# A change to a kernel

A Trainium2 kernel in Tile for eight cores. Each change is traced through the code before it is run; then its result is given, and at the end why.

## The inputs

From the reference program:

~~~python
kernel_name = 'mk_adj_resnorm_d2_adj_r2_16832d'
~~~

The reference program's inputs, by name, type and shape, before any split over the cores:

~~~text
x: bfloat16 [8, 1024, 64]
adj: bfloat16 [1024, 1024]
L0_gnn_H: bfloat16 [1024, 64]
L0_gnn_W: bfloat16 [64, 64]
L0_gnn_W_ind: bfloat16 [64, 64]
L0_gnn_a_node: bfloat16 [64]
L0_gnn_a_gn: bfloat16 [64]
L0_gnn_a_ge: bfloat16 [64]
L0_gnn_fcW: bfloat16 [64, 128]
L0_gnn_fcb: bfloat16 [128]
L0_gnn_av: bfloat16 [128]
L1_gnn_Wh: bfloat16 [8, 64, 128]
L1_gnn_bh: bfloat16 [8, 128]
L1_gnn_W_out: bfloat16 [1024, 64]
L1_gnn_b_out: bfloat16 [64]
~~~

## The kernel

This version passes the check below. Parts that the changes do not touch are left out, as marked.

~~~python
from concourse import mybir
import concourse.bass as bass
F32 = mybir.dt.float32
BF = mybir.dt.bfloat16
U16 = mybir.dt.uint16
I16 = mybir.dt.int16
ALU = mybir.AluOpType
ACT = mybir.ActivationFunctionType
AX = mybir.AxisListType
N = 1024
T = 8
F = 64
E = 64
NHEAD = 8
HID = 128
NPAIR = 6
EPS = 1e-5
BIG = 2.0 ** 100
def input_shard_spec():
    return {"x": (("core_a", "core_b", "hbm"), None, None)}
def kernel(tc, ins, outs):
    nc = tc.nc
# ... lines 23 to 25 left out
    with contextlib.ExitStack() as es:
        cp = es.enter_context(tc.sbuf_pool(name="const", bufs=1))
        l0 = contextlib.ExitStack()
        lp = l0.enter_context(tc.sbuf_pool(name="l0", bufs=1))
        wp = l0.enter_context(tc.sbuf_pool(name="l0work", bufs=2))
        p0 = l0.enter_context(tc.psum_pool(name="p0", bufs=1))
        def big(dt=F32):
            return p0.tile([128, N], dt, name="S", bufs=2)
        def bank(shape=(128, 512), dt=F32):
            return p0.tile(list(shape), dt, name="b", bufs=2)
        def turned():
            return p0.tile([128, N], BF, name="t", bufs=2)
        ok = cp.tile([128, NHEAD + 6, T], F32, name="ok")
        mine = cp.tile([128, T * 64], BF, name="mine")
        every = [cp.tile([128, 8, T * 32], BF, name=f"every{c}") for c in range(2)]
        ld, la = nc.sync.dma_start, nc.scalar.dma_start
        Hn = lp.tile([128, T, E], BF, name="Hn")
        ld(out=Hn[:], in_=ins["L0_gnn_H"][:, :].rearrange("(p t) e -> p t e", t=T))
        xn = lp.tile([128, T, F], BF, name="xn")
        la(out=xn[:], in_=ins["x"][0, :, :].rearrange("(p t) f -> p t f", t=T))
        WW = lp.tile([64, 128], BF, name="WW")
        ld(out=WW[:, 0:64], in_=ins["L0_gnn_W"][:, :])
        r3 = lp.tile([3, 64], BF, name="r3")
# ... lines 49 to 51 left out
        adjT = cp.tile([128, T, N], BF, name="adjT")
# ... lines 53 to 55 left out
        r2 = lp.tile([2, HID], BF, name="r2")
        ld(out=r2[0:1, :], in_=ins["L0_gnn_fcb"][:].rearrange("(o p) -> o p", o=1))
        ld(out=r2[1:2, :], in_=ins["L0_gnn_av"][:].rearrange("(o p) -> o p", o=1))
        fcW = cp.tile([64, HID], BF, name="fcW")
        ld(out=fcW[:], in_=ins["L0_gnn_fcW"][:, :])
        WhP = cp.tile([128, 4, HID], BF, name="WhP")
        for a in range(2):
            ld(out=WhP[64 * a:64 * a + 64, :, :], in_=ins["L1_gnn_Wh"][a::2, :, :].rearrange("j f d -> f j d"))
        bhr = cp.tile([NHEAD, HID], BF, name="bhr")
        ld(out=bhr[:], in_=ins["L1_gnn_bh"][:, :])
        Wo = cp.tile([128, NHEAD, 64], BF, name="Wo")
        ld(out=Wo[:], in_=ins["L1_gnn_W_out"][:, :].rearrange("(h d) c -> d h c", d=128))
        bo = cp.tile([128, 64], BF, name="bo")
        ld(out=bo[:], in_=ins["L1_gnn_b_out"][:].partition_broadcast(128))
        ident = cp.tile([128, 128], BF, name="ident")
# ... lines 71 to 73 left out
        nident = cp.tile([128, 128], BF, name="nident")
        g.tensor_scalar(out=nident[:], in0=ident[:], scalar1=-BIG, scalar2=None, op0=ALU.mult)
        iok = lp.tile([128, 512], I16, name="iok")
        g.iota(iok[:], pattern=[[1, 512]], base=0, channel_multiplier=0)
        stri = lp.tile([128, 128], BF, name="stri")
# ... lines 79 to 81 left out
        p1 = lp.tile([128, 1], F32, name="p1")
        g.iota(p1[:], pattern=[[0, 1]], base=1, channel_multiplier=1, allow_small_or_imprecise_dtypes=True)
        r0 = lp.tile([128, T + 1], F32, name="r0")
        v.memset(r0[:], 0.0)
        zer = lp.tile([128, T * E], BF, name="zer")
        v.memset(zer[:], 0.0)
        ones = cp.tile([128, 128], BF, name="ones")
        v.memset(ones[:], 1.0)
        neg1 = lp.tile([128, 1], F32, name="neg1")
        g.memset(neg1[:], -1.0)
        eps = cp.tile([128, 1], F32, name="eps")
        g.memset(eps[:], EPS)
        warm = cp.tile([128, 1], F32, name="warm")
        def warm_table(func, after):
            s.activation(out=warm[:], in_=after, func=func)
        hn = cp.tile([128, T, 65], BF, name="hn")
        g.memset(hn[:, :, 64:65], 1.0)
        xin = lp.tile([128, T, 65], BF, name="xin")
        xa = cp.tile([128, T, 65], BF, name="xa")
        g.memset(xa[:, :, 64:65], 1.0)
        selD = cp.tile([128, 4, 128], BF, name="selD")
# ... lines 103 to 106 left out
        sel = cp.tile([128, 4], BF, name="sel")
# ... lines 108 to 111 left out
        YT = cp.tile([128, NHEAD, N], BF, name="YT")
# ... lines 113 to 115 left out
        def bankb():
            return bank((128, N), BF)
        def transposes(dst, src_of_t, rows, r0=0):
            for t in range(T):
                pe.transpose(dst[r0:r0 + rows, t * 128:(t + 1) * 128], src_of_t(t), ident[:])
        def halves(ps, c):
            return ps[:].rearrange("p (q c) -> p q c", q=2)[:, :, 0:4 * c].rearrange("p q (t f) -> p q t f", t=4)
        def by_half(ap):
            return ap.rearrange("p (q t) f -> p q t f", q=2)
        m1 = lp.tile([128, T * E], BF, name="m1")
        v.tensor_scalar(out=m1[:], in0=Hn[:].rearrange("p t e -> p (t e)"), scalar1=0.0, scalar2=None, op0=ALU.is_gt)
        negn = lp.tile([128, T, E], BF, name="negn")
        v.tensor_scalar(out=negn[:].rearrange("p t e -> p (t e)"), in0=m1[:], scalar1=1.0, scalar2=BIG, op0=ALU.subtract, op1=ALU.mult)
        cs = lp.tile([128, T, E], F32, name="cs")
        v.tensor_tensor_scan(out=cs[:].rearrange("p t e -> p (t e)"), data0=m1[:], data1=zer[:], initial=0.0, op0=ALU.add, op1=ALU.add)
        v.tensor_copy(out=r0[:, 1:T + 1], in_=cs[:, :, E - 1])
        deg = lp.tile([128, T], BF, name="deg")
        v.tensor_tensor(out=deg[:], in0=r0[:, 1:T + 1], in1=r0[:, 0:T], op=ALU.subtract)
        ps = bank()
        pe.matmul(ps[:, 0:T], lhsT=stri[:], rhs=deg[:], start=True, stop=True)
        hd = lp.tile([128, T], F32, name="hd")
        v.tensor_scalar(out=hd[:], in0=deg[:], scalar1=0.5, scalar2=-0.5, op0=ALU.mult, op1=ALU.add)
        cen = lp.tile([128, T], F32, name="cen")
        v.scalar_tensor_tensor(out=cen[:], in0=ps[:, 0:T], scalar=-1.0, in1=hd[:], op0=ALU.mult, op1=ALU.subtract)
        pad = lp.tile([128, T], F32, name="pad")
        v.tensor_tensor(out=pad[:], in0=ps[:, 0:T], in1=r0[:, 0:T], op=ALU.subtract)
        ps = bankb()
        transposes(ps, lambda t: xn[:, t, :], 64)
        xT = lp.tile([64, N], BF, name="xT")
        s.copy(out=xT[:], in_=ps[0:64, :])
        xTn = lp.tile([64, N], BF, name="xTn")
        s.copy(out=xTn[:].rearrange("f (p t) -> f t p", t=T), in_=ps[0:64, :].rearrange("f (t p) -> f t p", t=T))
        ps = bankb()
        pe.transpose(ps[0:64, 0:64], WW[:, 0:64], ident[0:64, 0:64])
        pe.transpose(ps[0:64, 64:67], r3[:], ident[0:3, 0:3])
        WT = cp.tile([64, 67], BF, name="WT")
        s.copy(out=WT[:], in_=ps[0:64, 0:67])
        ps = bank()
        pe.matmul(ps[0:64, 0:2], lhsT=WT[:, 0:64], rhs=WT[:, 64:66], start=True, stop=True)
        W3 = lp.tile([64, 66], BF, name="W3")
        g.tensor_copy(out=W3[:, 0:64], in_=WW[:, 0:64])
        s.copy(out=W3[:, 64:66], in_=ps[0:64, 0:2])
        ps = big()
# ... lines 159 to 161 left out
        ps = bank()
        for t in range(T):
            pe.matmul(ps[:, t * 64:(t + 1) * 64], lhsT=xTn[:, t * 128:(t + 1) * 128], rhs=WW[:, 64:128], start=(t == 0), stop=True, skip_group_check=True)
        s.copy(out=xin[:, :, 0:64], in_=ps[:].rearrange("p (t f) -> p t f", t=T))
        sl = lp.tile([128, T], F32, name="sl")
        v.tensor_copy(out=sl[:].rearrange("p (q t) -> p q t", q=2), in_=hp[:, :, :, 64])
        v.scalar_tensor_tensor(out=sl[:], in0=sl[:], scalar=0.2, in1=sl[:], op0=ALU.mult, op1=ALU.max)
        lg = lp.tile([128, T, E], F32, name="lg")
        v.tensor_tensor(out=lg[:], in0=negn[:], in1=sl[:].unsqueeze(2).to_broadcast([128, T, E]), op=ALU.add)
        mt = lp.tile([128, E], BF, name="mt")
        v.tensor_reduce(out=mt[:], in_=lg[:].rearrange("p t e -> p e t"), axis=AX.X, op=ALU.max)
        s.copy(out=by_half(hn[:, :, 0:64]), in_=hp[:, :, :, 0:64])
        tn = cp.tile([128, T, 4], BF, name="tn")
        v.tensor_copy(out=by_half(tn[:, :, 2:3]), in_=hp[:, :, :, 65:66])
        v.tensor_tensor(out=by_half(tn[:, :, 3:4]), in0=hp[:, :, :, 65:66], in1=by_half(tn[:, :, 2:3]), op=ALU.subtract)
        ps = bankb()
        pe.transpose(ps[0:64, 0:128], mt[:], ident[:])
        mx = lp.tile([64, 1], F32, name="mx")
        v.tensor_reduce(out=mx[:], in_=ps[0:64, 0:128], axis=AX.X, op=ALU.max)
        dg = lp.tile([64, 64], BF, name="dg")
        v.tensor_scalar(out=dg[:], in0=ident[0:64, 0:64], scalar1=mx[:], scalar2=None, op0=ALU.mult)
        ps = bank()
# ... lines 184 to 186 left out
        al = lp.tile([128, T, E], BF, name="al")
        s.activation(out=al[:], in_=lg[:], func=ACT.Exp)
        ps = bank()
# ... lines 190 to 192 left out
        rZe = lp.tile([128, 1], F32, name="rZe")
        v.reciprocal(out=rZe[:], in_=ps[:, 64:65])
        agg = cp.tile([128, 64], BF, name="agg")
        v.tensor_scalar(out=agg[:], in0=ps[:, 0:64], scalar1=rZe[:], scalar2=None, op0=ALU.mult)
        ps = bankb()
        pe.transpose(ps[0:64, 0:128], agg[:], ident[:])
        agT = cp.tile([64, 128], BF, name="agT")
# ... lines 200 to 202 left out
        fcbav = cp.tile([128, 2], F32, name="fcbav")
        s.copy(out=fcbav[:], in_=ps2[:, 0:2])
        fcb16 = cp.tile([128, 2], BF, name="fcb16")
        s.copy(out=fcb16[:], in_=ps2[:, 0:2])
        avr = lp.tile([128, 128], BF, name="avr")
        g.tensor_copy(out=avr[:], in_=fcbav[:, 1:2].to_broadcast([128, 128]))
        ea = lp.tile([64, 64], F32, name="ea")
        s.activation(out=ea[:], in_=agT[:, 0:64], func=ACT.Exp)
        v.tensor_scalar(out=ea[:], in0=ea[:], scalar1=1.0, scalar2=-1.0, op0=ALU.min, op1=ALU.add)
        heT = lp.tile([64, 2, 64], BF, name="heT")
        v.tensor_tensor(out=heT[:], in0=ea[:].unsqueeze(1).to_broadcast([64, 2, 64]), in1=agT[:].rearrange("p (a e) -> p a e", a=2), op=ALU.max)
        ps = bank()
        pe.matmul(ps[:, 0:128], lhsT=fcW[:], rhs=heT[:].rearrange("p a e -> p (a e)"), start=True, stop=True)
        the = lp.tile([128, 128], BF, name="the")
        s.activation(out=the[:], in_=ps[:, 0:128], func=ACT.Tanh, bias=fcbav[:, 0:1])
        ps = bank()
# ... lines 219 to 221 left out
        te = lp.tile([128, 2, 2], BF, name="te")
        v.tensor_copy(out=te[:, :, 0], in_=ps[:, 64:66])
        v.tensor_tensor(out=te[:, :, 1], in0=ps[:, 64:66], in1=te[:, :, 0], op=ALU.subtract)
        l2 = cp.tile([128, T, E], F32, name="l2")
        v.tensor_tensor(out=l2[:], in0=negn[:], in1=ps[:, 0:64].unsqueeze(1).to_broadcast([128, T, E]), op=ALU.add)
        m2 = cp.tile([128, T], F32, name="m2")
# ... lines 228 to 230 left out
        def blockdiag(name, src, c, scale=1.0, bias=0.0):
            bd = lp.tile([128, 2, c], BF, name=name)
            g.memset(bd[:], 0.0)
            for a in range(2):
                g.tensor_scalar(out=bd[64 * a:64 * a + 64, a, :], in0=src[64 * a:64 * a + 64, :], scalar1=scale, scalar2=bias,
                                op0=ALU.mult, op1=ALU.add)
            return bd
# ... lines 238 to 240 left out
        NQ = 4 * T
        v.tensor_scalar(out=ok[:, NHEAD + 1, :], in0=deg[:], scalar1=1.0, scalar2=None, op0=ALU.is_ge)
        room = lp.tile([128, T], F32, name="room")
        v.tensor_tensor(out=room[:], in0=hd[:], in1=cen[:], op=ALU.subtract)
        v.tensor_scalar(out=ok[:, NHEAD + 2, :], in0=room[:], scalar1=511.0, scalar2=None, op0=ALU.is_le)
        SEL = lp.tile([128, T, 512], BF, name="SEL")
        for t in range(T):
            ab = wp.tile([128, 512], BF, name="ab")
            s.activation(out=ab[:], in_=iok[:], func=ACT.Abs, bias=cen[:, t:t + 1])
            v.tensor_scalar(out=SEL[:, t, :], in0=ab[:], scalar1=hd[:, t:t + 1], scalar2=None, op0=ALU.is_le)
        SNT = lp.tile([128, NQ, 128], BF, name="SNT")
# ... lines 252 to 254 left out
        ipv = halves(ip, 65)
# ... lines 256 to 261 left out
        pm = lp.tile([128, 4, T, E], BF, name="pm")
        for j in range(4):
            v.tensor_scalar(out=pm[:, j, :, :], in0=cs[:], scalar1=-128.0 * j, scalar2=None, op0=ALU.add)
        SET = lp.tile([128, NQ, E], BF, name="SET")
# ... lines 266 to 271 left out
        SEE = lp.tile([128, NQ // 2, 128], BF, name="SEE")
# ... lines 273 to 278 left out
        def gather_n(dst, q, rhs, start, stop):
            pe.matmul(dst, lhsT=SEL[:, q // 4, (q % 4) * 128:(q % 4 + 1) * 128], rhs=rhs, start=start, stop=stop, skip_group_check=True)
        def gather_e(dst, q, table, start, stop):
            pe.matmul(dst, lhsT=SEE[:, q // 2, :], rhs=table[:], start=start, stop=stop, skip_group_check=True)
        mask = cp.tile([128, T, N], BF, name="mask")
        ps = bank()
        pe.matmul(ps[:, 0:1], lhsT=fcW[:], rhs=ones[0:64, 0:1], start=True, stop=True)
        fcb2 = cp.tile([128, 2], F32, name="fcb2")
        g.tensor_copy(out=fcb2[:, 0:1], in_=fcbav[:, 0:1])
        v.tensor_tensor(out=fcb2[:, 1:2], in0=fcbav[:, 0:1], in1=ps[:, 0:1], op=ALU.subtract)
        rdg = lp.tile([128, 2, 2, 4], F32, name="rdg")
        pr = cp.tile([128, 2, T, 64], BF, name="pr")
        prT = lp.tile([64, 2, N], BF, name="prT")
        c2 = cp.tile([128, 2, T], F32, name="c2")
        def pair_score(k, src, slot_t, slot_f, slot_s):
            v.reciprocal(out=rdg[:, k, :, :], in_=rdg[:, k, :, :])
            pt_ = slot_t()
            pf = slot_f()
            sc = slot_s()
            th = wp.tile([128, N], BF, name="th")
            for c in range(2):
                v.tensor_tensor(out=pr[:, k, 4 * c:4 * c + 4, :], in0=src[:, c, :, 0:64], in1=rdg[:, k, c, :].unsqueeze(2).to_broadcast([128, 4, 64]), op=ALU.mult)
                for t in range(4 * c, 4 * c + 4):
                    pe.transpose(pt_[0:64, t * 128:(t + 1) * 128], pr[:, k, t, :], ident[:])
                cs_ = slice(c * 512, (c + 1) * 512)
                (v.tensor_copy if k else s.copy)(out=prT[:, k, cs_], in_=pt_[0:64, cs_])
                pe.matmul(pf[:, cs_], lhsT=fcW[:], rhs=prT[:, k, cs_], start=True, stop=True)
                s.activation(out=th[:, cs_], in_=pf[:, cs_], func=ACT.Tanh, bias=fcb2[:, k:k + 1])
            for t in range(T):
                pe.matmul(sc[:, t:t + 1], lhsT=th[:, t * 128:(t + 1) * 128], rhs=fcb16[:, 1:2], start=(t == 0), stop=(t == T - 1), skip_group_check=True)
            return sc
        v.tensor_scalar(out=rdg[:, 0, :, :], in0=ipv[:, :, :, 64], scalar1=1.0, scalar2=None, op0=ALU.max)
        sc = pair_score(0, ipv, lambda: big()[:].bitcast(BF), big, lambda: big()[:, 0:T])
        v.tensor_copy(out=c2[:, 0, :], in_=sc[:, 0:T])
        xi = cp.tile([128, T, 64], F32, name="xi")
        g.tensor_tensor(out=xi[:], in0=xn[:], in1=pr[:, 0, :, :], op=ALU.add)
        wps = bank((128, NQ, 4))
        for q in range(0, NQ, 2):
            for k in range(2):
                gather_n(wps[:, q + k, :], q + k, tn[:, q // 4, :], q + k == 0, False)
            gather_e(wps[:, q:q + 2, :], q, bte, False, q == NQ - 2)
        wl = lp.tile([128, NQ, 4], F32, name="wl")
        v.tensor_copy(out=wl[:], in_=wps[:])
        wb = lp.tile([128, NQ, 2], F32, name="wb")
        wlv = wl[:].rearrange("p q (a b) -> p q a b", a=2)
        v.tensor_tensor(out=wb[:], in0=wlv[:, :, :, 0], in1=wlv[:, :, :, 1], op=ALU.add)
        be = lp.tile([128, NQ], F32, name="be")
        s.activation(out=be[:], in_=wb[:, :, 1], func=ACT.Tanh, scale=0.5)
        w = lp.tile([128, NQ], F32, name="w")
        s.activation(out=w[:], in_=wb[:, :, 0], func=ACT.Exp)
        v.tensor_scalar(out=be[:], in0=be[:], scalar1=0.5, scalar2=0.5, op0=ALU.mult, op1=ALU.add)
        WU = lp.tile([128, NQ, 65], BF, name="WU")
        g.tensor_copy(out=WU[:, :, 64], in_=w[:])
        gp = big()
        gpv = halves(gp, 65)
        CH = 8
        for q0 in range(0, NQ, CH):
            d = bank((128, CH, 64))
            z = turned()[:].bitcast(F32).rearrange("p (k f) -> p k f", k=CH)
            for k in range(0, CH, 2):
                for kk in range(2):
                    gather_n(d[:, k + kk, :], q0 + k + kk, hn[:, (q0 + k) // 4, 0:64], k + kk == 0, False)
                gather_e(d[:, k:k + 2, :], q0 + k, baggm, False, k == CH - 2)
            for k in range(0, CH, 2):
                gather_e(z[:, k:k + 2, :], q0 + k, bagp, k == 0, False)
            tt = wp.tile([128, CH, 64], BF, name="tt")
            v.tensor_tensor(out=tt[:], in0=d[:], in1=be[:, q0:q0 + CH].unsqueeze(2).to_broadcast([128, CH, 64]), op=ALU.mult)
            pe.matmul(z.rearrange("p a f -> p (a f)"), lhsT=ident[:], rhs=tt[:].rearrange("p a f -> p (a f)"), start=False, stop=True, skip_group_check=True)
            ez = wp.tile([128, CH, 64], BF, name="ez")
            s.activation(out=ez[:], in_=z, func=ACT.Exp, bias=neg1[:])
            u = wp.tile([128, CH, 64], BF, name="u")
            v.scalar_tensor_tensor(out=u[:], in0=ez[:], scalar=1.0, in1=z, op0=ALU.min, op1=ALU.max)
            g.tensor_tensor(out=WU[:, q0:q0 + CH, 0:64], in0=u[:], in1=w[:, q0:q0 + CH].unsqueeze(2).to_broadcast([128, CH, 64]), op=ALU.mult)
            for q in range(q0, q0 + CH):
                t = q // 4
                pe.matmul(gpv[:, t // 4, t % 4, :], lhsT=SNT[:, q, :], rhs=WU[:, q, :], start=(q % 16 == 0), stop=(q % 4 == 3), skip_group_check=True)
        acol = cp.tile([128, 2, T], F32, name="acol")
        junk2 = cp.tile([128, N], BF, name="junk2")
        def column(name, src, value):
            col = cp.tile([128, 1], F32, name=name)
            v.tensor_scalar(out=col[:], in0=src, scalar1=0.0, scalar2=value, op0=ALU.mult, op1=ALU.add)
            return col
        def count_ones(i, one):
            v.tensor_scalar(out=junk2[:], in0=adjT[:, i, :], scalar1=one[:], scalar2=None, op0=ALU.is_equal, op1=ALU.add, accum_out=acol[:, 0, i:i + 1])
        one = column("one0", wb[:, 0, 0:1], 1.0)
        for i in range(4):
            count_ones(i, one)
        ps = bankb()
        for j in range(4):
            pe.transpose(ps[:, j * 128:(j + 1) * 128], WhP[:, j, :], ident[:])
        pe.transpose(ps[:, 512:512 + NHEAD], bhr[:], ident[0:NHEAD, 0:NHEAD])
        WhT = cp.tile([128, NHEAD, 64], BF, name="WhT")
        s.copy(out=WhT[:].rearrange("p h f -> p (h f)"), in_=ps[:, 0:512])
        bhT = cp.tile([128, NHEAD], F32, name="bhT")
        v.tensor_copy(out=bhT[:], in_=ps[:, 512:512 + NHEAD])
        bhb = cp.tile([128, NHEAD, 128], BF, name="bhb")
        s.copy(out=bhb[:], in_=bhT[:].unsqueeze(2).to_broadcast([128, NHEAD, 128]))
        ps = bank()
        for h in range(NHEAD):
            pe.matmul(ps[0:64, h * 64:(h + 1) * 64], lhsT=WhT[:, h, :], rhs=WhT[:, h, :], start=True, stop=True)
        G = cp.tile([64, NHEAD, 64], BF, name="G")
        s.copy(out=G[:], in_=ps[0:64, :].rearrange("p (h f) -> p h f", h=NHEAD))
        ps = bank()
        for j in range(4):
            pe.matmul(ps[:, j * 128:(j + 1) * 128], lhsT=WhT[:, 2 * j:2 * j + 2, :].rearrange("p a f -> p (a f)"),
                      rhs=Wo[:, 2 * j:2 * j + 2, :].rearrange("p a f -> p (a f)"), start=True, stop=True)
        WWP = cp.tile([128, 4, 64], BF, name="WWP")
# ... lines 386 to 388 left out
        ps = bank()
        for h in range(NHEAD):
            pe.matmul(ps[:, 0:64], lhsT=bhb[:, h, :], rhs=Wo[:, h, :], start=(h == 0), stop=(h == NHEAD - 1))
        bWo = cp.tile([128, 64], F32, name="bWo")
        s.activation(out=bWo[:], in_=ps[:, 0:64], func=ACT.Copy, scale=0.01)
        v.tensor_copy(out=rdg[:, 1, :, :], in_=gpv[:, :, :, 64])
        sc = pair_score(1, gpv, bankb, big, lambda: bank())
        dif = lp.tile([128, T, 64], F32, name="dif")
        v.scalar_tensor_tensor(out=dif[:], in0=pr[:, 1, :, :], scalar=-1.0, in1=pr[:, 0, :, :], op0=ALU.add, op1=ALU.subtract)
        cg = lp.tile([128, T], F32, name="cg")
        v.tensor_tensor(out=cg[:], in0=sc[:, 0:T], in1=c2[:, 0, :], op=ALU.subtract)
        s.activation(out=cg[:], in_=cg[:], func=ACT.Tanh, scale=0.5)
        v.tensor_scalar(out=cg[:], in0=cg[:], scalar1=0.5, scalar2=0.5, op0=ALU.mult, op1=ALU.add)
        warm_table(ACT.Sqrt, cg[:, 0:1])
        v.tensor_tensor(out=dif[:], in0=dif[:], in1=cg[:].unsqueeze(2).to_broadcast([128, T, 64]), op=ALU.mult)
        v.tensor_tensor(out=dif[:], in0=dif[:], in1=xi[:], op=ALU.add)
        def layernorm(src, wp):
            st = wp.tile([128, T, 6], F32, name="lnst")
            mv = wp.tile([128, T, 2], F32, name="lnmv")
            for t in range(T):
                v.bn_stats(out=st[:, t, :], in_=src[:, t, :])
            for t in range(T):
                v.bn_aggr(out=mv[:, t, :], in_=st[:, t, :])
            rs = wp.tile([128, T], F32, name="lnrs")
            s.activation(out=rs[:], in_=mv[:, :, 1], func=ACT.Sqrt, bias=eps[:])
            v.reciprocal(out=rs[:], in_=rs[:])
            return mv, rs
        def normed(eng, dst, src, mv, rs, dup=1):
            for t in range(T):
                eng.tensor_scalar(out=dst(t), in0=src[:, t:t + 1, :].to_broadcast([128, dup, 64]), scalar1=mv[:, t, 0:1], scalar2=rs[:, t:t + 1],
                                  op0=ALU.subtract, op1=ALU.mult)
        xd = cp.tile([128, T, 2, 64], BF, name="xd")
        mv, rs = layernorm(dif, lp)
        g.tensor_scalar(out=ok[:, NHEAD + 3, :], in0=mv[:, :, 1], scalar1=0.0, scalar2=None, op0=ALU.is_gt)
        nb = lp.tile([128, T], F32, name="nb")
# ... lines 424 to 438 left out
        def big(dt=F32):
            return psS.tile([128, N], dt, name="S")
        def acc():
            return psA.tile([128, N], F32, name="A")
        pb = tail.enter_context(tc.sbuf_pool(name="ptile", bufs=1, reuse_waits="tile"))
        rZ = cp.tile([128, NHEAD + 1, T], F32, name="rZ")
        pe_order = tail.enter_context(tc.manual_schedule(engines={mybir.EngineType.PE, mybir.EngineType.Pool}))
        warm_table(ACT.Exp, xd[:, T - 1, 0, 0:1])
        XD = pb.tile([128, N], BF, name="XD")
        XE = [pb.tile([128, N], BF, name=f"xe{k}") for k in range(2)]
        XO = [pb.tile([128, N], BF, name=f"xo{k}") for k in range(2)]
        HC = [slice(0, 512), slice(512, 1024)]
        def natural(ap):
            return ap.rearrange("f (p t) -> f t p", t=T)
        def ours(ap):
            return ap.rearrange("f (t p) -> f t p", t=T)
        y0 = big()
        D0 = acc()
        pd0 = pb.tile([128, N], BF, name="pd0")
        XDn = XD[:].rearrange("f (p t) -> f t p", t=T)
        for c in range(2):
            ps = big(BF)
            for t in range(4 * c, 4 * c + 4):
                pe.transpose(ps[:, t * 128:(t + 1) * 128], xd[:, t, :, :].rearrange("p a f -> p (a f)"), ident[:])
            v.tensor_copy(out=XDn[:, 4 * c:4 * c + 4, :], in_=ps[:, HC[c]].rearrange("f (t p) -> f t p", t=4))
            s.copy(out=XE[0][0:64, HC[c]], in_=ps[0:64, HC[c]])
            v.tensor_copy(out=XO[0][64:128, HC[c]], in_=ps[64:128, HC[c]])
        g.tensor_copy(out=XE[1][0:64, :], in_=XE[0][0:64, :])
        g.tensor_copy(out=XO[1][64:128, :], in_=XO[0][64:128, :])
        for c in range(2):
            pe.matmul(y0[:, HC[c]], lhsT=G[:, 0:2, :].rearrange("p a f -> p (a f)"), rhs=XD[0:64, HC[c]], start=True, stop=True)
            v.tensor_tensor(out=pd0[:, HC[c]], in0=y0[:, HC[c]], in1=XD[:, HC[c]], op=ALU.mult)
        for c in (1, 0):
            s.copy(out=YT[0:64, 0, HC[c]], in_=y0[0:64, HC[c]])
        for c in range(2):
            pe.matmul(D0[:, HC[c]], lhsT=selD[:, 0, :], rhs=pd0[:, HC[c]], start=True, stop=True)
            s.copy(out=ours(XE[0][64:128, :])[:, :, 64 * c:64 * c + 64], in_=D0[64:128, HC[c]].rearrange("f (p t) -> f t p", t=T))
        def products(j, by_act=False):
            ps = big()
            for c in range(2):
                pe.matmul(ps[:, c * 512:(c + 1) * 512], lhsT=G[:, 2 * j:2 * j + 2, :].rearrange("p a f -> p (a f)"),
                          rhs=XD[0:64, c * 512:(c + 1) * 512], start=True, stop=True)
            pd = pb.tile([128, N], BF, name=f"pd{j}")
            ys = wp.tile([128, N], BF, name="ys")
            (s.copy if by_act else v.tensor_copy)(out=ys[:], in_=ps[:])
            v.tensor_tensor(out=pd[:], in0=ys[:], in1=XD[:], op=ALU.mult)
            g.tensor_copy(out=YT[0:64, 2 * j, :], in_=ys[0:64, :])
            g.tensor_copy(out=YT[64:128, 2 * j + 1, :], in_=ys[64:128, :])
            return pd
        pds = [pd0]
        def shift_rows(pairs, Dp):
            for c in range(2):
                for j in pairs:
                    pe.matmul(Dp[:, HC[c]], lhsT=selD[:, j, :], rhs=pds[j][:, HC[c]], start=(j == pairs[0]), stop=(j == pairs[-1]))
            v.tensor_copy(out=ours(XE[1][64:128, :]), in_=natural(Dp[64:128, :]))
            v.tensor_copy(out=ours(XO[1][0:64, :]), in_=natural(Dp[0:64, :]))
        def first_odd():
            s.copy(out=YT[64:128, 1, :], in_=y0[64:128, :])
            v.tensor_copy(out=ours(XO[0][0:64, :]), in_=natural(D0[0:64, :]))
        STEPS = NHEAD * T
        LAG = 4
        pts = {}
        zcol = column("zcol", xd[:, 0, 0, 0:1], 0.0)
        def make_mask(i):
            v.tensor_scalar(out=mask[:, i, :], in0=adjT[:, i, :], scalar1=zcol[:], scalar2=None, op0=ALU.is_equal, op1=ALU.add, accum_out=acol[:, 1, i:i + 1])
# ... lines 504 to 506 left out
        def view(av):
            return av[:].rearrange("p (q c) -> p q c", q=2)[:, :, 0:260].rearrange("p q (t f) -> p q t f", t=4)
        def av_mm(avv, pt, vals, i):
            for t in range(T):
                pe.matmul(avv[:, t // 4, t % 4, :], lhsT=pt[:, t * 128:(t + 1) * 128], rhs=vals[:, i, :],
                          start=(i == 0 and t % 4 == 0), stop=(i == T - 1), skip_group_check=True)
        def s_mm(lhs, rhs, K, i, stop=True):
            sp = big()
            for c in range(2):
                cs = slice(c * 512, (c + 1) * 512)
                pe.matmul(sp[:, cs], lhsT=lhs[0:K, i * 128:(i + 1) * 128], rhs=rhs[0:K, cs], start=True, stop=stop)
            return sp
        def head_S(k):
            h, i = divmod(k, T)
            sp = s_mm(YT[:, h, :], (XO if h % 2 else XE)[0 if h < 2 else 1], 128, i)
            ex = pb.tile([128, N], BF, name="ex", bufs=4)
            s.activation(out=ex[:], in_=sp[:], func=ACT.Exp)
            pt = pb.tile([128, N], BF, name="pt", bufs=LAG + 4)
            (g if i in (2, 6) and h < NHEAD - 1 or i == 2 else v).tensor_tensor(out=pt[:], in0=ex[:], in1=adjT[:, i, :], op=ALU.mult)
            pts[k] = pt
        def normalised(avv, col, dst):
            v.reciprocal(out=rZ[:, col, :].rearrange("p (q t) -> p q t", q=2), in_=avv[:, :, :, 64])
            v.tensor_tensor(out=dst, in0=avv[:, :, :, 0:64],
                            in1=rZ[:, col, :].rearrange("p (q t) -> p q t", q=2).unsqueeze(3).to_broadcast([128, 2, 4, 64]), op=ALU.mult)
        avas, cats = {}, {}
        def turn(j, split=False):
            an = ans[j]
            avas[j] = pb.tile([128, N], BF, name=f"ava{j}")
            if not split:
                nc.sync.dma_start_transpose(out=avas[j][:].rearrange("p (t n) -> p t n", t=T), in_=an[:].rearrange("p q t a f -> p (q t a f)"))
                return
            ps = big(BF)
            transposes(ps, lambda t: an[:, t // 4, t % 4, :, :].rearrange("p a f -> p (a f)"), 128)
            s.copy(out=avas[j][:, 0:512], in_=ps[:, 0:512])
            v.tensor_copy(out=avas[j][:, 512:1024], in_=ps[:, 512:1024])
        def project(h, by_act=False):
            j, a = h // 2, h % 2
            u = big()
            for c in range(2):
                cs = slice(c * 512, (c + 1) * 512)
                pe.matmul(u[:, cs], lhsT=WhP[64 * a:64 * a + 64, j, :], rhs=avas[j][64 * a:64 * a + 64, cs], start=True, stop=True)
            cats[h] = pb.tile([128, N], BF, name=f"cat{h}")
            if by_act:
                s.activation(out=cats[h][:], in_=u[:], func=ACT.Relu, bias=bhT[:, h:h + 1])
            else:
                v.tensor_scalar(out=cats[h][:], in0=u[:], scalar1=bhT[:, h:h + 1], scalar2=0.0, op0=ALU.add, op1=ALU.max)
        def prefetch_out():
            g.memset(h2v[:, :, 64:65], 1.0)
            g.memset(Y2[64:128, :], 1.0)
        h2v = pb.tile([128, T, 65], BF, name="h2v")
        Y2 = pb.tile([128, N], BF, name="Y2")
        due = {}
        for m in range(STEPS):
            due.setdefault(m + LAG + {0: 2, 1: 1, 2: 1}.get(m % T, 0), []).append(m)
        extra = {1: [first_odd], 4: [lambda: pds.append(products(1))], 7: [lambda: pds.append(products(2))], 10: [lambda: pds.append(products(3, True))], 13: [lambda: shift_rows((1, 2, 3), big())]}
        for i in range(T):
            extra.setdefault(T * min(i + 2, T - 1) + (5 if i < 6 else 2), []).append(lambda i=i: make_mask(i))
        extra.setdefault(T + 6, []).append(prefetch_out)
        for j in range(3):
            k0 = (2 * j + 2) * T + LAG
            extra.setdefault(k0, []).append(lambda j=j: turn(j))
            extra.setdefault(k0 + T - 2, []).append(lambda j=j: project(2 * j))
            extra.setdefault(k0 + T + 3, []).append(lambda j=j: project(2 * j + 1))
        for k in range(STEPS + LAG + 3):
            if k < STEPS:
                head_S(k)
            for f in extra.get(k, []):
                f()
            for m in due.get(k, []):
# ... lines 576 to 579 left out
                if i == T - 1:
                    if h % 2 == 0:
                        ans[h // 2] = wp.tile([128, 2, 4, 2, 64], BF, name="an")
# ... lines 583 to 585 left out
        def houts(lhs, rhs, last=False):
            for t in range(T):
                pe.matmul(hout[:, t, :], lhsT=lhs[:, t * 128:(t + 1) * 128], rhs=rhs, start=first[0], stop=last, skip_group_check=True)
                first[0] = False
# ... lines 590 to 600 left out
        h2a = pb.tile([128, T, 67], BF, name="h2a")
        v.scalar_tensor_tensor(out=h2a[:, :, 0:64], in0=hout, scalar=0.99, in1=bWo[:].unsqueeze(1).to_broadcast([128, T, 64]),
                               op0=ALU.mult, op1=ALU.add)
        for i in range(T):
            nc.sync.dma_start(out=h2v[:, i, 0:64], in_=h2a[16 * i:16 * i + 16, :, 0:64])
        junk = acc()
        def keep_warm(n):
            for _ in range(n):
                pe.matmul(junk[:, 0:512], lhsT=ident[:], rhs=XE[0][:, 0:512], start=True, stop=True, skip_group_check=True)
        keep_warm(4)
        X2 = pb.tile([66, N], BF, name="X2")
        hT = [big(BF), big(BF)]
        for c in range(2):
            for t in range(4 * c, 4 * c + 4):
                pe.transpose(hT[c][0:64, t * 128:(t + 1) * 128], h2a[:, t, 0:64], ident[:])
        keep_warm(8)
        sq = wp.tile([128, T, 64], F32, name="lnsq")
        s.activation(out=sq[:], in_=h2a[:, :, 0:64], func=ACT.Square)
        D2 = pb.tile([128, T], F32, name="D2")
        v.tensor_reduce(out=D2[:], in_=sq[:], axis=AX.X, op=ALU.add, negate=True)
        v.tensor_copy(out=h2a[:, :, 64], in_=D2[:])
        g.tensor_scalar(out=ok[:, NHEAD + 4, :], in0=D2[:], scalar1=0.0, scalar2=None, op0=ALU.is_lt)
        v.tensor_tensor(out=h2a[:, :, 65], in0=D2[:], in1=h2a[:, :, 64], op=ALU.subtract)
        ps = big(BF)
        transposes(ps, lambda t: h2a[:, t, 64:66], 2, 64)
        v.tensor_copy(out=X2[64:66, :], in_=ps[64:66, :])
        Y2v = Y2[0:64, :].rearrange("f (p t) -> f t p", t=T)
# ... lines 628 to 634 left out
        def out_S(i):
            by_pe = i % 2 == 1
            sp = s_mm(Y2, X2, 66, i, not by_pe)
            pt = pb.tile([128, N], BF, name="pt", bufs=LAG + 4)
# ... lines 639 to 643 left out
            else:
                lm = wp.tile([128, N], F32, name="lm")
# ... lines 646 to 657 left out
        res = pb.tile([128, T, 64], F32, name="res")
        pos = pb.tile([128, T, 64], F32, name="pos")
# ... lines 660 to 662 left out
        st = pb.tile([128, T, 6], F32, name="st")
        mv = pb.tile([128, T, 2], F32, name="mv")
        rs = pb.tile([128, T], F32, name="rs")
        nb = pb.tile([128, T], F32, name="nb")
        HT = [slice(0, 4), slice(4, 8)]
# ... lines 668 to 688 left out
        seen = pb.tile([128, T], F32, name="seen")
        g.tensor_tensor(out=seen[:], in0=acol[:, 0, :], in1=acol[:, 1, :], op=ALU.add)
        g.tensor_scalar(out=ok[:, NHEAD + 5, :], in0=seen[:], scalar1=float(N), scalar2=None, op0=ALU.is_ge)
        in_range = pb.tile([128, NHEAD + 1, T], F32, name="in_range")
# ... lines 693 to 695 left out
        okb = pb.tile([128, (NHEAD + 6) * T], BF, name="okb")
# ... lines 697 to 699 left out
        total = pb.tile([1, 2], F32, name="total")
        s.activation(out=pos[0:1, :, :].rearrange("p t f -> p (t f)")[:, 0:(NHEAD + 6) * T], in_=cnt[0:1, 0:(NHEAD + 6) * T], func=ACT.Copy, accum_out=total[:, 0:1])
        slow = cp.tile([1, 1], mybir.dt.int32, name="slow")
        g.tensor_scalar(out=slow[:], in0=total[:, 0:1], scalar1=128.0 * (NHEAD + 6) * T, scalar2=None, op0=ALU.is_lt)
        def general():
            with tc.sbuf_pool(name="gen", bufs=1) as fb, tc.sbuf_pool(name="genwork", bufs=2) as fw, tc.psum_pool(name="genp", bufs=2) as fp:
                def wide(dt=F32):
                    return fp.tile([128, N], dt, name="wide")
                def small(dt=F32):
                    return fp.tile([128, 512], dt, name="small")
                adjn = fb.tile([128, T, N], BF, name="adjn")
                nc.sync.dma_start(out=adjn[:], in_=ins["adj"][:, :].rearrange("(p t) m -> p t m", t=T))
                bhB = fb.tile([128, NHEAD * HID], BF, name="bhB")
                nc.sync.dma_start(out=bhB[:], in_=ins["L1_gnn_bh"][:, :].rearrange("h d -> (h d)").partition_broadcast(128))
                aggB = fb.tile([128, E, 64], BF, name="aggB")
# ... lines 715 to 722 left out
                aeB = fb.tile([128, 64], F32, name="aeB")
                v.tensor_copy(out=aeB[:], in_=ps[:, 0:64])
                hg = fb.tile([128, T], F32, name="hg")
                v.tensor_tensor(out=hg[:], in0=tn[:, :, 2], in1=tn[:, :, 3], op=ALU.add)
                v.tensor_scalar(out=hg[:], in0=hg[:], scalar1=0.5, scalar2=None, op0=ALU.mult)
                z = fb.tile([128, E, 64], F32, name="z")
                ez = fb.tile([128, E, 64], F32, name="ez")
                gs = fb.tile([128, T, 64], F32, name="gs")
                for t in range(T):
                    be = fw.tile([128, E], F32, name="be")
                    s.activation(out=be[:], in_=aeB[:], func=ACT.Tanh, scale=0.5, bias=hg[:, t:t + 1])
                    v.tensor_scalar(out=be[:], in0=be[:], scalar1=0.5, scalar2=0.5, op0=ALU.mult, op1=ALU.add)
                    cf = fw.tile([128, E], F32, name="cf")
                    zc = fw.tile([128, 1], F32, name="zc")
# ... lines 737 to 750 left out
                gT = fb.tile([64, N], BF, name="gT")
                v.tensor_copy(out=gT[:], in_=ps[0:64, :])
                ps = wide()
                th = fb.tile([128, N], BF, name="th")
# ... lines 755 to 760 left out
                cg = fb.tile([128, T], F32, name="cg")
# ... lines 762 to 767 left out
                y = fb.tile([128, T, 2, 64], BF, name="y")
                mv, rs = layernorm(gs, fb)
                normed(v, lambda t: y[:, t, :, :], gs, mv, rs, dup=2)
                def both_orders(name, src_of_t, rows):
                    ps = wide(BF)
                    transposes(ps, src_of_t, rows)
                    q_ = fb.tile([rows, N], BF, name=name + "q")
                    n_ = fb.tile([rows, N], BF, name=name + "n")
                    v.tensor_copy(out=q_[:], in_=ps[0:rows, :])
                    v.tensor_copy(out=n_[:].rearrange("f (p t) -> f t p", t=T), in_=ps[0:rows, :].rearrange("f (t p) -> f t p", t=T))
                    return q_, n_
                def gat(hq, hk, vals, t, width):
# ... lines 780 to 782 left out
                    sm = fw.tile([128, N], F32, name="sm")
                    v.tensor_tensor(out=sm[:], in0=ps[:], in1=adjn[:, t, :], op=ALU.mult)
                    eq = fw.tile([128, N], F32, name="eq")
                    v.tensor_scalar(out=eq[:], in0=sm[:], scalar1=0.0, scalar2=-1e16, op0=ALU.is_equal, op1=ALU.mult)
                    v.tensor_tensor(out=sm[:], in0=sm[:], in1=eq[:], op=ALU.add)
                    nm = fw.tile([128, 2], F32, name="nm")
                    v.tensor_reduce(out=nm[:, 0:1], in_=sm[:], axis=AX.X, op=ALU.max, negate=True)
                    p_ = fw.tile([128, N], BF, name="p_")
# ... lines 791 to 795 left out
                    pts_ = fw.tile([128, N], BF, name="pts_")
# ... lines 797 to 800 left out
                    r = fw.tile([128, width], F32, name=f"r{width}")
# ... lines 802 to 804 left out
                h2 = fb.tile([128, T, 64], F32, name="h2")
                for h in range(NHEAD):
# ... lines 807 to 809 left out
                    for nm_, src in (("hq", yq), ("hk", yn)):
# ... lines 811 to 813 left out
                        hh = fw.tile([128, N], BF, name=nm_)
# ... lines 815 to 819 left out
                    hv = fw.tile([128, T, HID], BF, name="hv")
                    v.tensor_copy(out=hv[:].rearrange("p t d -> p (t d)"), in_=ps[:])
                    for t in range(T):
                        r = gat(hs[0], hs[1], lambda i: hv[:, i, :], t, HID)
                        v.tensor_tensor(out=r[:], in0=r[:], in1=bhB[:, h * HID:(h + 1) * HID], op=ALU.add)
                        ct = fw.tile([128, HID], BF, name="ct")
# ... lines 826 to 828 left out
                        cT = fw.tile([128, 128], BF, name="cT")
# ... lines 830 to 836 left out
                h2b = fb.tile([128, T, 64], BF, name="h2b")
# ... lines 838 to 842 left out
                ov = fb.tile([128, T, 64], BF, name="ov")
# ... lines 844 to 863 left out
~~~

## The check

Each version is built for the chip and then run in the instruction-level simulator with its race detector on. The run must end, and the outputs must be finite and agree with the reference within bounds. A version can fail by a data race, a semaphore race, a deadlock, NaN or inf, wrong values, a read of memory that it has not written, or a refusal by the build. The simulator fills memory that was never written with NaN and refuses most reads of bytes that still belong to an earlier tile. Tile gives a tile its slot at its first write; tiles of one tag take their slots in the order in which the code first writes them, while other ready work may be reordered; a deadlock over slots is found when the kernel is built.

## Change 1, to the kernel above

~~~diff
--- before.py
+++ after.py
@@ -300,28 +300,21 @@
                 v.tensor_tensor(out=pr[:, k, 4 * c:4 * c + 4, :], in0=src[:, c, :, 0:64], in1=rdg[:, k, c, :].unsqueeze(2).to_broadcast([128, 4, 64]), op=ALU.mult)
                 for t in range(4 * c, 4 * c + 4):
                     pe.transpose(pt_[0:64, t * 128:(t + 1) * 128], pr[:, k, t, :], ident[:])
+            for c in range(2):
                 cs_ = slice(c * 512, (c + 1) * 512)
-                (v.tensor_copy if k else s.copy)(out=prT[:, k, cs_], in_=pt_[0:64, cs_])
+                (v.tensor_copy if k and c == 0 else s.copy)(out=prT[:, k, cs_], in_=pt_[0:64, cs_])
                 pe.matmul(pf[:, cs_], lhsT=fcW[:], rhs=prT[:, k, cs_], start=True, stop=True)
                 s.activation(out=th[:, cs_], in_=pf[:, cs_], func=ACT.Tanh, bias=fcb2[:, k:k + 1])
             for t in range(T):
                 pe.matmul(sc[:, t:t + 1], lhsT=th[:, t * 128:(t + 1) * 128], rhs=fcb16[:, 1:2], start=(t == 0), stop=(t == T - 1), skip_group_check=True)
             return sc
-        v.tensor_scalar(out=rdg[:, 0, :, :], in0=ipv[:, :, :, 64], scalar1=1.0, scalar2=None, op0=ALU.max)
-        sc = pair_score(0, ipv, lambda: big()[:].bitcast(BF), big, lambda: big()[:, 0:T])
-        v.tensor_copy(out=c2[:, 0, :], in_=sc[:, 0:T])
-        xi = cp.tile([128, T, 64], F32, name="xi")
-        g.tensor_tensor(out=xi[:], in0=xn[:], in1=pr[:, 0, :, :], op=ALU.add)
         wps = bank((128, NQ, 4))
         for q in range(0, NQ, 2):
             for k in range(2):
                 gather_n(wps[:, q + k, :], q + k, tn[:, q // 4, :], q + k == 0, False)
             gather_e(wps[:, q:q + 2, :], q, bte, False, q == NQ - 2)
-        wl = lp.tile([128, NQ, 4], F32, name="wl")
-        v.tensor_copy(out=wl[:], in_=wps[:])
         wb = lp.tile([128, NQ, 2], F32, name="wb")
-        wlv = wl[:].rearrange("p q (a b) -> p q a b", a=2)
-        v.tensor_tensor(out=wb[:], in0=wlv[:, :, :, 0], in1=wlv[:, :, :, 1], op=ALU.add)
+        v.tensor_reduce(out=wb[:], in_=wps[:].rearrange("p q (a b) -> p q a b", a=2), axis=AX.X, op=ALU.add)
         be = lp.tile([128, NQ], F32, name="be")
         s.activation(out=be[:], in_=wb[:, :, 1], func=ACT.Tanh, scale=0.5)
         w = lp.tile([128, NQ], F32, name="w")
@@ -329,6 +322,13 @@
         v.tensor_scalar(out=be[:], in0=be[:], scalar1=0.5, scalar2=0.5, op0=ALU.mult, op1=ALU.add)
         WU = lp.tile([128, NQ, 65], BF, name="WU")
         g.tensor_copy(out=WU[:, :, 64], in_=w[:])
+        v.tensor_scalar(out=rdg[:, 0, :, :], in0=ipv[:, :, :, 64], scalar1=1.0, scalar2=None, op0=ALU.max)
+        sc = pair_score(0, ipv, lambda: big()[:].bitcast(BF), big, lambda: big()[:, 0:T])
+        v.tensor_copy(out=c2[:, 0, :], in_=sc[:, 0:T])
+        xi = cp.tile([128, T, 64], F32, name="xi")
+        g.tensor_tensor(out=xi[:], in0=xn[:], in1=pr[:, 0, :, :], op=ALU.add)
+        pr1 = lp.tile([128, T, 64], F32, name="pr1")
+        g.tensor_scalar(out=pr1[:], in0=pr[:, 0, :, :], scalar1=1.0, scalar2=None, op0=ALU.add)
         gp = big()
         gpv = halves(gp, 65)
         CH = 8
@@ -348,7 +348,7 @@
             s.activation(out=ez[:], in_=z, func=ACT.Exp, bias=neg1[:])
             u = wp.tile([128, CH, 64], BF, name="u")
             v.scalar_tensor_tensor(out=u[:], in0=ez[:], scalar=1.0, in1=z, op0=ALU.min, op1=ALU.max)
-            g.tensor_tensor(out=WU[:, q0:q0 + CH, 0:64], in0=u[:], in1=w[:, q0:q0 + CH].unsqueeze(2).to_broadcast([128, CH, 64]), op=ALU.mult)
+            (v if q0 + CH == NQ else g).tensor_tensor(out=WU[:, q0:q0 + CH, 0:64], in0=u[:], in1=w[:, q0:q0 + CH].unsqueeze(2).to_broadcast([128, CH, 64]), op=ALU.mult)
             for q in range(q0, q0 + CH):
                 t = q // 4
                 pe.matmul(gpv[:, t // 4, t % 4, :], lhsT=SNT[:, q, :], rhs=WU[:, q, :], start=(q % 16 == 0), stop=(q % 4 == 3), skip_group_check=True)
@@ -394,14 +394,16 @@
         v.tensor_copy(out=rdg[:, 1, :, :], in_=gpv[:, :, :, 64])
         sc = pair_score(1, gpv, bankb, big, lambda: bank())
         dif = lp.tile([128, T, 64], F32, name="dif")
-        v.scalar_tensor_tensor(out=dif[:], in0=pr[:, 1, :, :], scalar=-1.0, in1=pr[:, 0, :, :], op0=ALU.add, op1=ALU.subtract)
+        g.tensor_tensor(out=dif[:], in0=pr[:, 1, :, :], in1=pr1[:], op=ALU.subtract)
         cg = lp.tile([128, T], F32, name="cg")
         v.tensor_tensor(out=cg[:], in0=sc[:, 0:T], in1=c2[:, 0, :], op=ALU.subtract)
         s.activation(out=cg[:], in_=cg[:], func=ACT.Tanh, scale=0.5)
         v.tensor_scalar(out=cg[:], in0=cg[:], scalar1=0.5, scalar2=0.5, op0=ALU.mult, op1=ALU.add)
         warm_table(ACT.Sqrt, cg[:, 0:1])
-        v.tensor_tensor(out=dif[:], in0=dif[:], in1=cg[:].unsqueeze(2).to_broadcast([128, T, 64]), op=ALU.mult)
-        v.tensor_tensor(out=dif[:], in0=dif[:], in1=xi[:], op=ALU.add)
+        for c, en in ((0, v), (1, g)):
+            h = slice(4 * c, 4 * c + 4)
+            en.tensor_tensor(out=dif[:, h, :], in0=dif[:, h, :], in1=cg[:, h].unsqueeze(2).to_broadcast([128, 4, 64]), op=ALU.mult)
+            en.tensor_tensor(out=dif[:, h, :], in0=dif[:, h, :], in1=xi[:, h, :], op=ALU.add)
         def layernorm(src, wp):
             st = wp.tile([128, T, 6], F32, name="lnst")
             mv = wp.tile([128, T, 2], F32, name="lnmv")
@@ -455,24 +457,22 @@
         y0 = big()
         D0 = acc()
         pd0 = pb.tile([128, N], BF, name="pd0")
-        XDn = XD[:].rearrange("f (p t) -> f t p", t=T)
+        XS = pb.tile([128, N], BF, name="XS")
         for c in range(2):
             ps = big(BF)
             for t in range(4 * c, 4 * c + 4):
                 pe.transpose(ps[:, t * 128:(t + 1) * 128], xd[:, t, :, :].rearrange("p a f -> p (a f)"), ident[:])
-            v.tensor_copy(out=XDn[:, 4 * c:4 * c + 4, :], in_=ps[:, HC[c]].rearrange("f (t p) -> f t p", t=4))
-            s.copy(out=XE[0][0:64, HC[c]], in_=ps[0:64, HC[c]])
-            v.tensor_copy(out=XO[0][64:128, HC[c]], in_=ps[64:128, HC[c]])
-        g.tensor_copy(out=XE[1][0:64, :], in_=XE[0][0:64, :])
-        g.tensor_copy(out=XO[1][64:128, :], in_=XO[0][64:128, :])
-        for c in range(2):
-            pe.matmul(y0[:, HC[c]], lhsT=G[:, 0:2, :].rearrange("p a f -> p (a f)"), rhs=XD[0:64, HC[c]], start=True, stop=True)
-            v.tensor_tensor(out=pd0[:, HC[c]], in0=y0[:, HC[c]], in1=XD[:, HC[c]], op=ALU.mult)
-        for c in (1, 0):
-            s.copy(out=YT[0:64, 0, HC[c]], in_=y0[0:64, HC[c]])
+            v.tensor_copy(out=XS[:, HC[c]], in_=ps[:, HC[c]])
+            g.tensor_copy(out=XE[0][0:64, HC[c]], in_=XS[0:64, HC[c]])
+            pe.matmul(y0[:, HC[c]], lhsT=G[:, 0:2, :].rearrange("p a f -> p (a f)"), rhs=XS[0:64, HC[c]], start=True, stop=True)
+            v.tensor_tensor(out=pd0[:, HC[c]], in0=y0[:, HC[c]], in1=XS[:, HC[c]], op=ALU.mult)
+            s.copy(out=YT[0:64, 0, :].rearrange("f (p t) -> f t p", t=T)[:, 4 * c:4 * c + 4, :], in_=y0[0:64, HC[c]].rearrange("f (t p) -> f t p", t=4))
         for c in range(2):
             pe.matmul(D0[:, HC[c]], lhsT=selD[:, 0, :], rhs=pd0[:, HC[c]], start=True, stop=True)
-            s.copy(out=ours(XE[0][64:128, :])[:, :, 64 * c:64 * c + 64], in_=D0[64:128, HC[c]].rearrange("f (p t) -> f t p", t=T))
+            s.copy(out=XE[0][64:128, HC[c]], in_=D0[64:128, HC[c]])
+        g.tensor_copy(out=XO[0][64:128, :], in_=XS[64:128, :])
+        g.tensor_copy(out=XE[1][0:64, :], in_=XS[0:64, :])
+        g.tensor_copy(out=XO[1][64:128, :], in_=XS[64:128, :])
         def products(j, by_act=False):
             ps = big()
             for c in range(2):
@@ -493,13 +493,15 @@
             v.tensor_copy(out=ours(XE[1][64:128, :]), in_=natural(Dp[64:128, :]))
             v.tensor_copy(out=ours(XO[1][0:64, :]), in_=natural(Dp[0:64, :]))
         def first_odd():
-            s.copy(out=YT[64:128, 1, :], in_=y0[64:128, :])
-            v.tensor_copy(out=ours(XO[0][0:64, :]), in_=natural(D0[0:64, :]))
+            s.copy(out=natural(YT[64:128, 1, :]), in_=ours(y0[64:128, :]))
+            v.tensor_copy(out=XO[0][0:64, :], in_=D0[0:64, :])
+        def natural_x():
+            v.tensor_copy(out=natural(XD[:]), in_=ours(XS[:]))
         STEPS = NHEAD * T
         LAG = 4
         pts = {}
-        zcol = column("zcol", xd[:, 0, 0, 0:1], 0.0)
         def make_mask(i):
+            zcol = column(f"zcol{i}", rZ[:, min(i + 2, T - 1) - 1, 0:1], 0.0)
             v.tensor_scalar(out=mask[:, i, :], in0=adjT[:, i, :], scalar1=zcol[:], scalar2=None, op0=ALU.is_equal, op1=ALU.add, accum_out=acol[:, 1, i:i + 1])
         avs = {}
         ans = {}
@@ -558,7 +560,7 @@
         due = {}
         for m in range(STEPS):
             due.setdefault(m + LAG + {0: 2, 1: 1, 2: 1}.get(m % T, 0), []).append(m)
-        extra = {1: [first_odd], 4: [lambda: pds.append(products(1))], 7: [lambda: pds.append(products(2))], 10: [lambda: pds.append(products(3, True))], 13: [lambda: shift_rows((1, 2, 3), big())]}
+        extra = {1: [first_odd], 2: [natural_x], 4: [lambda: pds.append(products(1))], 7: [lambda: pds.append(products(2))], 10: [lambda: pds.append(products(3, True))], 13: [lambda: shift_rows((1, 2, 3), big())]}
         for i in range(T):
             extra.setdefault(T * min(i + 2, T - 1) + (5 if i < 6 else 2), []).append(lambda i=i: make_mask(i))
         extra.setdefault(T + 6, []).append(prefetch_out)
@@ -606,7 +608,7 @@
         junk = acc()
         def keep_warm(n):
             for _ in range(n):
-                pe.matmul(junk[:, 0:512], lhsT=ident[:], rhs=XE[0][:, 0:512], start=True, stop=True, skip_group_check=True)
+                pe.matmul(junk[:, 0:512], lhsT=ident[:], rhs=XS[:, 0:512], start=True, stop=True, skip_group_check=True)
         keep_warm(4)
         X2 = pb.tile([66, N], BF, name="X2")
         hT = [big(BF), big(BF)]
~~~

### Trace

1. The diff, hunk by hunk.
 - `pair_score`: the two-half loop is split, so all eight transposes into `pt_` come first; for k=1 the second `prT` half is copied by ScalarE.
 - `wl` is dropped and `wb` becomes one `tensor_reduce` from PSUM `wps`. `pair_score(0)` and `xi` move below the `wps` block; `pr1` (F32, pool l0) is new.
 - The last chunk of `WU` goes to VectorE.
 - `dif` is formed by `g` from `pr1`, then its halves are split over `v` and `g`.
 - In the tail, `XS` (2 KiB per partition) is new in `ptile`; `y0`, `pd0`, `D0`, `YT`, `XE`, `XO` are rebuilt from it.
 - `first_odd` swaps its layouts, and `natural_x` at k=2 fills `XD`.
 - `zcol` becomes `zcol{i}`, made inside `make_mask` from `rZ[:, min(i + 2, T - 1) - 1, 0:1]`.
 - `keep_warm` reads `XS`.

2. `pair_score(0)` slots. Tag `S` has 2 slots, and `ip` appears to hold one (its tile line is left out). `pt_` takes the other at its first transpose. `pf` needs a slot at its first matmul. Could that block? The slot of `ip` is released once `pr` half c=1 has read it, and that read now stands before any `pf` write. The `sc` tile, third in order, takes the slot of `pt_` after the `prT` copies. `gp` is first written afterwards. Every release depends only on earlier work, so no cycle arises.

3. Does `pair_score(1)` suffer? Its slots are `bankb`, `big`, `bank`. `gp` holds one `S` slot, and `pf` takes the slot freed by the old `sc`, which the `c2` copy has read. In tag `b`, `pt_` and `sc` are two tiles, and `bWo` has read the preceding bank before. The ScalarE copy of half 1 reads PSUM, which that engine may do; `pt_` is one 2 KiB bank, both halves shared by `v` and `s`, and Tile serializes a same-bank pair of engines. This closes.

4. `wb` arithmetic. The view `p q (a b) -> p q a b` is [128, 32, 2, 2]; reducing the innermost axis gives [128, 32, 2], the sum of b=0 and b=1 that `wlv[..., 0] + wlv[..., 1]` gave. Output is F32 with one PSUM input. The Trainium skill's PSUM page allows VectorE to read PSUM. `wps` is fully written: 32 × 4 columns, closed by the stop at q=30. Equal.

5. `dif`. Old: (pr1half − 1) − pr0. New: pr[1] − (pr[0] + 1), the same value up to rounding. `pr1` is written by `g` after `pr[:, 0]`. All operands of the `g` operations (`pr`, `pr1`, `dif`, `cg`, `xi`) are SBUF, so the ban on GpSimd touching PSUM is not met. Halves 0:4 and 4:8 cover T=8. `WU` on `v` for q0=24 reads SBUF `u` and `w`; its writes are tracked as before.

6. Tail layout. `XS` columns are in (t p) order, as the transposes produce. `y0`, `pd0` and `D0` follow that order. `XE[0][0:64]`, `XE[0][64:128]` and `XO[0][0:64]` were wanted in (t p) order, and straight copies now keep it. `YT[0:64, 0, :]` must be (p t): viewed as f t p it receives t range 4c..4c+3 from `y0`'s half c. `first_odd` writes `natural(YT[64:128, 1, :])` from `ours(y0[...])`, the same mapping. `natural_x` writes `XD` at k=2; the first reader is `products(1)` at k=4. `XO[0][64:128]` is written by `g` before head 1. Correct.

7. PE order with the manual schedule: four transposes into `ps` 0, `y0` c=0, four transposes into `ps` 1, `y0` c=1. Could `ps` 1 starve if `psS` has two slots (its line is left out)? `ps` 0 has a single reader, `v.tensor_copy(out=XS[:, HC[0]]...)`, which needs only the first transposes. Its release does not depend on any later PE work. `y0` then lives until `first_odd` at k=1, after `head_S(1)`; the heads share the remaining slot, each freed by its own Exp. No cycle.

8. `zcol{i}`: who writes the bytes of `rZ` first? Only `normalised(avv, col, dst)` is printed as writing `rZ[:, col, :]`; its call in the loop is in left-out lines, but sits within the loop `for m in due.get(k, [])`, where a head ends at i = 7. For m = 8h+7, m % 8 = 7 adds nothing, so `due` is at k = 8h+11.

9. First trip: i=0 gives k = 8·2+5 = 21 and column min(2,7)−1 = 1. Head 1 is due at 8+11 = 19. 19 < 21, so column 1 is written. Middle trip: i=4 gives k = 53, column 5; head 5 is due at 51. Written. i=5: k = 56+5 = 61, column 6; head 6 is due at 59. Written.

10. Last trips: i=6 gives min(8,7) = 7 and offset 2 because i is not below 6, so k = 58 and the column is 6. i=7 is the same: k = 58, column 6. Head 6's last step is m = 55, due at k = 59. So `column("zcol6", rZ[:, 6, 0:1], 0.0)` and `zcol7` stand in the code one trip before head 6 is normalised. Within a trip `extra` also runs before `due`. Can a scheduler order the later write first? No: the read is traced first, so the write is a write-after-read and waits for it.

11. Is anything else filling `rZ[:, 6, :]`? The tile is made once with `cp.tile`, with no memset printed, and each head has its own column. The old code read `xd[:, 0, 0, 0:1]`, long written, so this moved read loses its producer. The bytes are unwritten, filled with NaN: 0·NaN + 0 is NaN, `is_equal` against it gives 0, and `mask` rows 6 and 7 would be empty. `seen` would then fall below N and select `general`, so output values might even survive; the bad read comes first.

12. Remaining: `keep_warm` reads `XS`, written long before. `zcol{i}` names are distinct, a few bytes each; the space total cannot be formed.

13. Weighing: steps 2 to 7 close. Steps 8 to 11 leave one fault, certain on every schedule: `zcol6` and `zcol7` read `rZ` column 6 before its first write. The NaN it yields is a consequence, met after the read itself. The forecast is a read of never-written memory.

Verdict before the run: it reads memory that it has not written, or goes out of bounds (chance of passing: 6 in 100).

### Result

The version read memory that it had not written, or went out of bounds.

~~~text
concourse.bass_interp.WorkerFailure: Worker process crashed during simulation: 1 (exit code 1), 2 (exit code 1), 3 (exit code 1), 4 (exit code 1), 5 (exit code 1), 6 (exit code 1), 7 (exit code 1), 8 (exit code 1)
Worker 1 raised RuntimeError: Attempt to read data for sbuf tensor rZ_905 (id: 127) accessed memory that's uninitialized
(The other workers' errors are in this exception's `raised`, and on stderr.)
~~~

## Trying a fix

Steps 10 and 11 found this fault. The tensor rZ_905 in worker 1's message is the tile `rZ`, and the read is that of `zcol6` and `zcol7` at k = 58, before the k = 59 of column 6; all eight workers crashed. For i of 6 and 7 a repair needs column 5, due at 51.

~~~diff
--- before.py
+++ after.py
@@ -502,5 +502,5 @@
         pts = {}
         def make_mask(i):
-            zcol = column(f"zcol{i}", rZ[:, min(i + 2, T - 1) - 1, 0:1], 0.0)
+            zcol = column(f"zcol{i}", rZ[:, min(i + 2, T - 1) - (1 if i < 6 else 2), 0:1], 0.0)
             v.tensor_scalar(out=mask[:, i, :], in0=adjT[:, i, :], scalar1=zcol[:], scalar2=None, op0=ALU.is_equal, op1=ALU.add, accum_out=acol[:, 1, i:i + 1])
         avs = {}
~~~

Masks 0 to 5 keep columns 1 to 6, each due two trips before its read. Masks 6 and 7 read column 5 at k = 58, seven trips after k = 51. No tile, slot or instruction is added, so the space total stays. The likely column index of `normalised` rests on left-out lines. Faults after k = 58 or wrong values could still have been hidden, but the traced layouts agree, so a pass is likely. Chance of passing: 88 in 100.

The patched version passed the check.

The run confirms that reading column 5 for masks 6 and 7 removes the refused read; the patched version was not run on a chip. The patch changes only those two reads, so the refused read was one of them, of column 6. The patch cures the fault; the only order it brings is that these two reads wait for the write of column 5. These two masks may now start once head 5 is normalised. Column 5 was not the only repair: the offset 2 in `extra.setdefault` could be raised instead, so that both land past trip 59.

## Why change 1 failed

A read traced before the first write of its bytes is not ordered behind that write by the dependencies that Tile draws from traced order. The rule that decides, that a read of unwritten memory is refused, comes from the stated check. Before the change, one `zcol` was made from `xd[:, 0, 0, 0:1]`, written before the loop, so the trip of `make_mask` did not matter.

On a chip (not run) the column would hold leftover bytes. `scalar1=0.0` times a finite leftover gives zero; NaN or inf would make `mask` wrong and drop `seen`, sending the kernel to `general`. Harm depends on the leftover.

The trace in hindsight. The forecast was right: the message names the tile, and the patch that passed changes only the two reads in question. Step 10 decided it; steps 8 and 9 supplied the counts, which recount correctly.

Step 8 rested on left-out lines for the call of `normalised`; the message confirms that part of `rZ` was unwritten, though it does not print which column. The patched version is consistent with the placing of that call. Step 7 left the slots of `psS` open, and step 2 the tile line of `ip`; the patched version keeps those lines and builds. Step 11's account of NaN in `mask` was never reached, since the read itself is refused.

To carry over. When a scheduled helper's input is moved to a buffer filled during the loop, compute the trip of each read and of its write for every index, the clamped last ones above all.
